# Attention phase: PSUM banks divided anew between the row-maximum scores and the probability-times-value output, with a finer output copy

A Trainium2 kernel in raw Bass, reviewed for correctness before it was run.

## The reference

~~~python
import numpy as np
import jax
import jax.numpy as jnp
def _softmax(x, axis=-1):
    return jax.nn.softmax(x, axis=axis)
def _gelu(x):
    return jax.nn.gelu(x, approximate=True)
def _silu(x):
    return jax.nn.silu(x)
def _sigmoid(x):
    return jax.nn.sigmoid(x)
def _layernorm(x, axis=-1, eps=1e-05):
    m = jnp.mean(x, axis=axis, keepdims=True)
    v = jnp.var(x, axis=axis, keepdims=True)
    return (x - m) / jnp.sqrt(v + eps)
def _scatter_add(tgt, idx, src, axis=0):
    return tgt.at[idx].add(src)
def _segment_sum(src, seg, n):
    return jax.ops.segment_sum(src, seg, n)
kernel_name = 'mk_seq_postln_d1_jaxref_r8_49c300'
def setup_inputs(seed: int=0):
    np.random.seed(seed)
    _w = jnp.asarray
    def _L0_attn_setup():
        import math
        import jax, jax.numpy as jnp
        import numpy as np
        D_MODEL = 128
        NUM_HEADS = 16
        HEAD_DIM = D_MODEL // NUM_HEADS
        B, T = (4, 256)
        def _get_slopes(n_heads: int) -> np.ndarray:
            def pow2_slopes(n):
                start = 2 ** (-2 ** (-(math.log2(n) - 3)))
                return [start * start ** i for i in range(n)]
            if math.log2(n_heads).is_integer():
                return np.array(pow2_slopes(n_heads), dtype=np.float32)
            closest = 2 ** math.floor(math.log2(n_heads))
            slopes = pow2_slopes(closest)
            slopes += pow2_slopes(2 * closest)[0::2][:n_heads - closest]
            return np.array(slopes[:n_heads], dtype=np.float32)
        key = jax.random.key(seed)
        ks = jax.random.split(key, 6)
        init = 0.02
        return {'x': jax.random.normal(ks[0], (B, T, D_MODEL), dtype=jnp.float32), 'wq': jax.random.normal(ks[1], (D_MODEL, D_MODEL), dtype=jnp.float32) * init, 'wk': jax.random.normal(ks[2], (D_MODEL, D_MODEL), dtype=jnp.float32) * init, 'wv': jax.random.normal(ks[3], (D_MODEL, D_MODEL), dtype=jnp.float32) * init, 'wo': jax.random.normal(ks[4], (D_MODEL, D_MODEL), dtype=jnp.float32) * init, 'bo': jnp.zeros((D_MODEL,), dtype=jnp.float32)}
    _L0_attn_in = _L0_attn_setup()
    def _L0_ffn_setup():
        import jax, jax.numpy as jnp
        import numpy as np
        D_IN, D_HID = (128, 512)
        def _ternary(key, shape):
            return jax.random.randint(key, shape, -1, 2).astype(jnp.float32)
        def _tlin(x, w, s):
            return jnp.einsum('bsi,oi->bso', x, w) * s
        key = jax.random.key(seed)
        ks = jax.random.split(key, 12)
        inv = lambda fan: 1.0 / np.sqrt(fan).astype(np.float32)
        return {'x': jax.random.normal(ks[0], (4, 256, D_IN), dtype=jnp.float32), 'w1_w': _ternary(ks[1], (D_HID, D_IN)), 'w1_s': jax.random.uniform(ks[2], (D_HID,), dtype=jnp.float32) * inv(D_IN), 'w2_w': _ternary(ks[3], (D_HID, D_IN)), 'w2_s': jax.random.uniform(ks[4], (D_HID,), dtype=jnp.float32) * inv(D_IN), 'h1_w': _ternary(ks[5], (D_HID, D_HID)), 'h1_s': jax.random.uniform(ks[6], (D_HID,), dtype=jnp.float32) * inv(D_HID), 'h2_w': _ternary(ks[7], (D_HID, D_HID)), 'h2_s': jax.random.uniform(ks[8], (D_HID,), dtype=jnp.float32) * inv(D_HID), 'w3_w': _ternary(ks[9], (D_IN, D_HID)), 'w3_s': jax.random.uniform(ks[10], (D_IN,), dtype=jnp.float32) * inv(D_HID)}
    _L0_ffn_in = _L0_ffn_setup()
    _d = {'L0_attn_x': _L0_attn_in['x'], 'L0_attn_wq': _L0_attn_in['wq'], 'L0_attn_wk': _L0_attn_in['wk'], 'L0_attn_wv': _L0_attn_in['wv'], 'L0_attn_wo': _L0_attn_in['wo'], 'L0_attn_bo': _L0_attn_in['bo'], 'L0_ffn_w1_w': _L0_ffn_in['w1_w'], 'L0_ffn_w1_s': _L0_ffn_in['w1_s'], 'L0_ffn_w2_w': _L0_ffn_in['w2_w'], 'L0_ffn_w2_s': _L0_ffn_in['w2_s'], 'L0_ffn_h1_w': _L0_ffn_in['h1_w'], 'L0_ffn_h1_s': _L0_ffn_in['h1_s'], 'L0_ffn_h2_w': _L0_ffn_in['h2_w'], 'L0_ffn_h2_s': _L0_ffn_in['h2_s'], 'L0_ffn_w3_w': _L0_ffn_in['w3_w'], 'L0_ffn_w3_s': _L0_ffn_in['w3_s']}
    _x0 = _d['L0_attn_x']
    _d['L0_attn_x'] = jax.random.normal(jax.random.fold_in(jax.random.key(seed), 1), (32, 256, 128), dtype=_x0.dtype)
    del _x0
    return _d
def reference(L0_attn_x, L0_attn_wq, L0_attn_wk, L0_attn_wv, L0_attn_wo, L0_attn_bo, L0_ffn_w1_w, L0_ffn_w1_s, L0_ffn_w2_w, L0_ffn_w2_s, L0_ffn_h1_w, L0_ffn_h1_s, L0_ffn_h2_w, L0_ffn_h2_s, L0_ffn_w3_w, L0_ffn_w3_s):
    def _L0_attn_ref(x, wq, wk, wv, wo, bo):
        import math
        import jax, jax.numpy as jnp
        import numpy as np
        D_MODEL = 128
        NUM_HEADS = 16
        HEAD_DIM = D_MODEL // NUM_HEADS
        B, T = (4, 256)
        def _get_slopes(n_heads: int) -> np.ndarray:
            def pow2_slopes(n):
                start = 2 ** (-2 ** (-(math.log2(n) - 3)))
                return [start * start ** i for i in range(n)]
            if math.log2(n_heads).is_integer():
                return np.array(pow2_slopes(n_heads), dtype=np.float32)
            closest = 2 ** math.floor(math.log2(n_heads))
            slopes = pow2_slopes(closest)
            slopes += pow2_slopes(2 * closest)[0::2][:n_heads - closest]
            return np.array(slopes[:n_heads], dtype=np.float32)
        Bx, Tx, _ = x.shape
        H, Dh = (NUM_HEADS, HEAD_DIM)
        scale = math.sqrt(Dh)
        q = (x @ wq.T).reshape(Bx, Tx, H, Dh).transpose(0, 2, 1, 3)
        k = (x @ wk.T).reshape(Bx, Tx, H, Dh).transpose(0, 2, 1, 3)
        v = (x @ wv.T).reshape(Bx, Tx, H, Dh).transpose(0, 2, 1, 3)
        attn = jnp.einsum('bhqd,bhkd->bhqk', q, k) / scale
        pos = jnp.arange(Tx)
        dist = -jnp.abs(pos[None, :] - pos[:, None]).astype(jnp.float32)
        slopes = jnp.asarray(_get_slopes(H))
        attn = attn + slopes[None, :, None, None] * dist[None, None, :, :]
        attn = jax.nn.softmax(attn, axis=-1)
        out = jnp.einsum('bhqk,bhkd->bhqd', attn, v)
        out = out.transpose(0, 2, 1, 3).reshape(Bx, Tx, H * Dh)
        return out @ wo.T + bo
    def _L0_ffn_ref(x, w1_w, w1_s, w2_w, w2_s, h1_w, h1_s, h2_w, h2_s, w3_w, w3_s):
        import jax, jax.numpy as jnp
        import numpy as np
        D_IN, D_HID = (128, 512)
        def _ternary(key, shape):
            return jax.random.randint(key, shape, -1, 2).astype(jnp.float32)
        def _tlin(x, w, s):
            return jnp.einsum('bsi,oi->bso', x, w) * s
        h = jax.nn.silu(_tlin(x, w1_w, w1_s)) * _tlin(x, w2_w, w2_s)
        h = jax.nn.gelu(_tlin(h, h1_w, h1_s), approximate=False)
        h = jax.nn.gelu(_tlin(h, h2_w, h2_s), approximate=False)
        return _tlin(h, w3_w, w3_s)
    x = L0_attn_x
    x = _layernorm(x + _L0_attn_ref(x, L0_attn_wq, L0_attn_wk, L0_attn_wv, L0_attn_wo, L0_attn_bo), axis=-1)
    x = _layernorm(x + _L0_ffn_ref(x, L0_ffn_w1_w, L0_ffn_w1_s, L0_ffn_w2_w, L0_ffn_w2_s, L0_ffn_h1_w, L0_ffn_h1_s, L0_ffn_h2_w, L0_ffn_h2_s, L0_ffn_w3_w, L0_ffn_w3_s), axis=-1)
    return x
_drawn_inputs = setup_inputs
def setup_inputs(seed=0):
    import zlib
    import numpy as np
    out = dict(_drawn_inputs(seed))
    spreads = {'L0_attn_bo': (0.0, 0.1)}
    factors = {'L0_attn_wq': 8.0,
     'L0_attn_wk': 8.0,
     'L0_attn_wv': 5.463,
     'L0_attn_wo': 5.554,
     'L0_ffn_w1_w': 8.0,
     'L0_ffn_w1_s': 8.0,
     'L0_ffn_w2_w': 8.0,
     'L0_ffn_w2_s': 8.0,
     'L0_ffn_h1_w': 8.0,
     'L0_ffn_h1_s': 8.0,
     'L0_ffn_h2_w': 8.0,
     'L0_ffn_h2_s': 8.0,
     'L0_ffn_w3_w': 8.0,
     'L0_ffn_w3_s': 8.0}
    for name, (base, spread) in spreads.items():
        noise = np.random.default_rng([zlib.crc32(name.encode()), seed]).standard_normal(out[name].shape)
        drawn = base * np.exp(spread * noise) if base else spread * noise
        out[name] = jnp.asarray(drawn.astype(out[name].dtype))
    for name, factor in factors.items():
        out[name] = (out[name] * factor).astype(out[name].dtype)
    return out
~~~

## The kernel before

This version passed the check below.

Parts that the change does not touch are left out, as marked.

~~~python
from contextlib import ExitStack
import numpy as np
import concourse.bass as bass
from concourse import mybir
F32 = mybir.dt.float32
F32R = mybir.dt.float32r
BF16 = mybir.dt.bfloat16
ACT = mybir.ActivationFunctionType
ALU = mybir.AluOpType
AX_X = mybir.AxisListType.X
AX_XY = mybir.AxisListType.XY
P = 128
BATCH = 32
SEQ = 256
D = 128
HEADS = 16
DH = D // HEADS
BLK = SEQ // P
HALF = HEADS // 2
GROUP = 4
VCOLS = 32
HID = 512
KT = HID // P
CHUNK = 512
CB = CHUNK // P
CHUNKS = BATCH * SEQ // CHUNK
EPS = 1e-5
N_PIECES = 8
DMA = 16
STACK = 3 * DH
MROW = P - 2
KA = MROW
STEPS_T = (MROW - STACK - 4) // BLK
CORNER = P - STEPS_T
QH, QL, KH, KL = range(4)
def slopes():
    start = 2.0 ** (-2.0 ** (-(np.log2(HEADS) - 3)))
    return [float(np.float32(start * start ** i)) for i in range(HEADS)]
def runs(n_or_value):
    return not isinstance(n_or_value, int) or n_or_value > 0
def wait(eng, sem, value):
    if runs(value):
        eng.wait_ge(sem, value)
def wait_apart(eng, sem, value, passed):
    wait(eng, sem, value)
    if not isinstance(value, int):
        eng.sem_inc(passed, 1)
def live(index, count):
    return not isinstance(index, int) or 0 <= index < count
def drive(eng, step, first, loop_from, loop_to, last, unroll):
    for t in range(first, loop_from):
        step(t, t % 2)
    with eng.Fori(0, (loop_to - loop_from) // unroll, 1) as i:
        for u in range(unroll):
            step(i * unroll + (loop_from + u), (loop_from + u) % 2)
    for t in range(loop_to, last + 1):
        step(t, t % 2)
def attention(nc, wts, x, xT, wqT, wkT, wvT, woT, bo, qscale, ident, corner, rows, x1_dram, qk_dram, raw_w, lo_max):
    slope = slopes()
    with ExitStack() as ctx:
        def sb(name, shape, dt=F32):
            return ctx.enter_context(nc.sbuf_tensor(name, shape, dt))
        def sem(name):
            return ctx.enter_context(nc.semaphore(name))
        wq_sb, wk_sb, wv_sb, wo_sb = (sb(n, [P, D]) for n in ("wq_sb", "wk_sb", "wv_sb", "wo_sb"))
        bo_sb = sb("bo_sb", [P, D])
        qscale_sb = sb("qscale_sb", [P, 1])
        id_sb = sb("id_sb", [P, P])
        idb_sb = sb("idb_sb", [P, P], BF16)
        corner_f = sb("corner_f", [P, CORNER])
        corner_sb = sb("corner_sb", [P, BLK, CORNER], BF16)
        rows_sb = sb("rows_sb", [P, 2, SEQ])
        minus_half = sb("minus_half", [P, BLK])
        qk_stack = [sb(f"qk_stack{i}", [P, 2, HEADS, SEQ], F32R) for i in range(2)]
        q_stack, k_stack = ([tile[:, n, :, :] for tile in qk_stack] for n in range(2))
        probs = sb("probs", [P, HALF, BLK * SEQ])
        v_aug = [sb(f"v_aug{i}", [P, BLK, HEADS, VCOLS]) for i in range(2)]
        xT_sb = [sb(f"xT_sb{i}", [P, SEQ]) for i in range(2)]
        qk_sb = sb("qk_sb", [P, 4, SEQ], F32R)
        x_sb = [sb(f"x_sb{i}", [P, BLK, D]) for i in range(2)]
        xb_sb = [sb(f"xb_sb{i}", [P, BLK, D]) for i in range(2)]
        negmax = sb("negmax", [P, 2, HALF, BLK])
        mrow_hi = [sb(f"mrow_hi{i}", [BLK * HALF, P], F32R) for i in range(2)]
        mrow_lo = [sb(f"mrow_lo{i}", [BLK * HALF, P], F32R) for i in range(2)]
        o_sb = sb("o_sb", [P, HEADS // GROUP, SEQ])
        recip = sb("recip", [P, BLK, HEADS])
        o_norm = sb("o_norm", [P, BLK, D])
        oT_sb = sb("oT_sb", [P, SEQ])
        res = [sb(f"res{i}", [P, BLK, D]) for i in range(2)]
        bn6 = sb("bn6", [P, BLK, 6])
        meanvar = [sb(f"meanvar{i}", [P, BLK, 2]) for i in range(2)]
        vareps = sb("vareps", [P, BLK])
        rstd = sb("rstd", [P, BLK])
        x1_sb = [sb(f"x1_sb{i}", [P, BLK, D]) for i in range(2)]
        raw = sb("raw", [P, 2, 2, HID])
        ps_a = [ctx.enter_context(nc.psum_tensor(f"ps_a{i}", [P, 512], F32)) for i in range(2)]
        ps_b = [ctx.enter_context(nc.psum_tensor(f"ps_b{i}", [P, 512], F32)) for i in range(2)]
        ps_o = [ctx.enter_context(nc.psum_tensor(f"ps_o{i}", [P, 512], F32)) for i in range(2)]
        ps_m = [ctx.enter_context(nc.psum_tensor(f"ps_m{i}", [P, 512], F32)) for i in range(2)]
        passed = {e: sem(f"passed_{e}") for e in ("sp", "dve", "pool")}
        qk_const_landed = sem("qk_const_landed")
        const_landed = sem("const_landed")
        const_set = sem("const_set")
        rows_landed = sem("rows_landed")
        rows_laid = sem("rows_laid")
        v_laid = sem("v_laid")
        xT_landed, x_landed = sem("xT_landed"), sem("x_landed")
        qk_done, qk_hi, qk_lo = sem("qk_done"), sem("qk_hi"), sem("qk_lo")
        spilled = sem("spilled")
        stacked = [sem(f"stacked{i}") for i in range(2)]
        v_done, v_copied = sem("v_done"), sem("v_copied")
        scores_a, max_done = sem("scores_a"), sem("max_done")
        mT_done, m_hi, m_lo = sem("mT_done"), sem("m_hi"), sem("m_lo")
        m_landed = [sem(f"m_landed{i}") for i in range(2)]
        scores_b, exp_done = sem("scores_b"), sem("exp_done")
        pv_done, o_copied = sem("pv_done"), sem("o_copied")
        o_turned, recip_done, normed = sem("o_turned"), sem("recip_done"), sem("normed")
        oT_done, oT_copied = sem("oT_done"), sem("oT_copied")
        wo_done, res_done = sem("wo_done"), sem("res_done")
        bn_done, stats_done = sem("bn_done"), sem("stats_done")
        eps_done, rstd_done = sem("eps_done"), sem("rstd_done")
        xb_done, x1_done, x1_stored = sem("xb_done"), sem("x1_done"), sem("x1_stored")
        raw_landed, raw_split = [sem(f"raw_landed{i}") for i in range(2)], sem("raw_split")
        raw_hi, lo_seen = sem("raw_hi"), sem("lo_seen")
        pieces = []
        for (hi, lo), src in zip(wts, raw_w):
            kt = hi.shape[1]
            for a in range(0, kt, 2):
                pieces.append((hi[:, a:min(a + 2, kt), :], lo[:, a:min(a + 2, kt), :],
                               src[:, a:min(a + 2, kt), :]))
        piece_step = [-2, -2, -1, -1, 0, 0, 1, 1]
        assert len(pieces) == N_PIECES == len(piece_step)
        def raw_piece(n):
            return raw[:, n % 2, 0:pieces[n][2].shape[1], 0:pieces[n][2].shape[2]]
        N_CONST, N_QK_CONST = 5, 3
        STEPS = dict(first=-2, loop_from=3, loop_to=BATCH - 3, last=BATCH, unroll=2)
        FIRST = STEPS["first"]
        block = ctx.enter_context(nc.Block())
        @block.sync
        def _(sp):
# ... lines 141 to 148 left out
            sp.dma_start(x_sb[0][:], x[0].rearrange("(a p) d -> p a d", p=P)).then_inc(x_landed, DMA)
            def stack(b, par, hf):
                heads = slice(hf * HALF, (hf + 1) * HALF)
                sp.dma_start(qk_stack[par][0:STACK, :, heads, :].bitcast(F32),
                             qk_dram[par, :, :, :, heads, :].rearrange("n r d h t -> (r d) n h t")).then_inc(stacked[hf], DMA)
            def spill(par):
                src = qk_sb[:].bitcast(F32)
                flat = qk_dram[par].rearrange("n r d h t -> (d h) (n r) t")
                sp.dma_start(flat[:, 1:5, :], src).then_inc(spilled, DMA)
                sp.dma_start(flat[:, 0:6:5, :], src[:, QH:KL:KH, :]).then_inc(spilled, DMA)
            def max_rows(b, par, hf):
                wait_apart(sp, m_lo, b * 2 + hf + 1, passed["sp"])
                for r, src in enumerate((mrow_hi[hf], mrow_lo[hf])):
                    dst = q_stack[par][MROW + r:MROW + r + 1, hf * HALF:(hf + 1) * HALF, :]
                    sp.dma_start(dst.bitcast(F32).rearrange("p h (b q) -> p (h b) q", b=BLK),
                                 src[:].bitcast(F32)).then_inc(m_landed[hf], DMA)
            def step(t, s):
                if live(t + 1, BATCH):
                    wait_apart(sp, spilled, (t + 2) * 2 * DMA, passed["sp"])
                    wait_apart(sp, scores_b, t * HEADS, passed["sp"])
                    stack(t + 1, 1 - s, 1)
                if live(t, BATCH):
                    max_rows(t, s, 1)
                if live(t - 2, BATCH):
                    wait_apart(sp, x1_done, t - 1, passed["sp"])
                    wait_apart(sp, x1_stored, (t - 2) * DMA, passed["sp"])
                    sp.dma_start(x1_dram[t - 2], x1_sb[s][:]).then_inc(x1_stored, DMA)
                if live(t + 3, BATCH) and live(t + 1, BATCH):
                    wait_apart(sp, v_done, t + 2, passed["sp"])
                    wait_apart(sp, xT_landed, (t + 3) * DMA, passed["sp"])
                    sp.dma_start(xT_sb[1 - s][:], xT[t + 3]).then_inc(xT_landed, DMA)
                if live(t + 2, BATCH):
                    wait_apart(sp, qk_lo, (t + 2) * 2 + 2, passed["sp"])
                    if live(t, BATCH):
                        wait_apart(sp, stacked[0], (t + 1) * DMA, passed["sp"])
                        wait_apart(sp, stacked[1], (t + 1) * DMA, passed["sp"])
                    spill(s)
                    wait_apart(sp, spilled, (t + 3) * 2 * DMA, passed["sp"])
                    if live(t, BATCH):
                        wait_apart(sp, scores_b, t * HEADS + HALF, passed["sp"])
                    if isinstance(t, int) and t < 0:
                        sp.wait_ge(rows_laid, 2 * (t + 3))
                    stack(t + 2, s, 0)
                if live(t + 1, BATCH):
                    max_rows(t + 1, 1 - s, 0)
                if live(t + 1, BATCH) and live(t, BATCH):
                    wait_apart(sp, xb_done, t, passed["sp"])
                    wait_apart(sp, x_landed, (t + 1) * DMA, passed["sp"])
                    sp.dma_start(x_sb[1 - s][:], x[t + 1].rearrange("(a p) d -> p a d", p=P)).then_inc(x_landed, DMA)
            drive(sp, step, **STEPS)
            sp.wait_ge(x1_done, BATCH)
            sp.wait_ge(x1_stored, (BATCH - 1) * DMA)
            sp.dma_start(x1_dram[BATCH - 1], x1_sb[(BATCH - 1) % 2][:]).then_inc(x1_stored, DMA)
            sp.wait_ge(x1_stored, BATCH * DMA)
        @block.tensor
        def _(pe):
            def add_corner(ps):
                out = ps[:].rearrange("p (b c) -> p b c", c=P)[:, 0:4:3, STEPS_T:P]
                return pe.matmul(out, idb_sb[:], corner_sb[:], start=False, stop=True, skip_group_check=True)
            def score_max(b, par, h):
                if h % HALF == 0:
                    wait(pe, stacked[h // HALF], (b + 1) * DMA)
                wait(pe, max_done, b * HEADS + h - 1)
                ps = ps_a[h % 2]
                for qb in range(BLK):
                    pe.matmul(ps[:, qb * SEQ:(qb + 1) * SEQ], q_stack[par][0:KA, h, qb * P:(qb + 1) * P],
                              k_stack[par][0:KA, h, :], start=(qb == 0), stop=False, skip_group_check=True)
            def score_exp(b, par, h):
                if h % HALF == 0:
                    wait(pe, m_landed[h // HALF], (b + 1) * 2 * DMA)
                wait(pe, exp_done, b * HEADS + h - 1)
                ps = ps_b[h % 2]
                for kb in range(BLK):
                    pe.matmul(ps[:, kb * SEQ:(kb + 1) * SEQ], k_stack[par][:, h, kb * P:(kb + 1) * P],
                              q_stack[par][:, h, :], start=(kb == 0), stop=False, skip_group_check=True)
            def pv(b, par, j):
                if j == 0:
                    wait(pe, v_copied, b + 1)
                wait(pe, exp_done, b * HEADS + GROUP * (j + 1))
                if j % 2 == 0:
                    wait(pe, o_copied, b * 2 + j // 2 - 1)
                for kb in range(BLK):
                    for g in range(GROUP):
                        h = j * GROUP + g
                        mm = pe.matmul(ps_o[j // 2][VCOLS * g:VCOLS * (g + 1), (j % 2) * SEQ:(j % 2 + 1) * SEQ],
                                       v_aug[par][:, kb, h, :], probs[:, h % HALF, kb * SEQ:(kb + 1) * SEQ],
                                       start=(kb == 0), stop=(kb == BLK - 1), skip_group_check=True)
                mm.then_inc(pv_done, 1)
            def turn_max(b, hf):
                wait(pe, max_done, b * HEADS + (hf + 1) * HALF)
                pe.transpose(ps_m[0][0:BLK * HALF, 0:P], negmax[:, hf, :, :].rearrange("p h a -> p (h a)"),
                             id_sb[:]).then_inc(mT_done, 1)
            def turn_o(b, qb):
                wait(pe, o_copied, b * 2 + 2)
                for j in range(HEADS // GROUP):
                    mm = pe.transpose(ps_m[qb][:, j * P:(j + 1) * P], o_sb[:, j, qb * P:(qb + 1) * P], id_sb[:])
                mm.then_inc(o_turned, 1)
            def step(t, s):
                if isinstance(t, int) and t == FIRST + 1:
                    pe.wait_ge(const_landed, N_CONST * DMA)
                    pe.wait_ge(const_set, 2)
                for k in range(HEADS):
                    if live(t + 1, BATCH):
                        score_max(t + 1, 1 - s, k)
                    if live(t, BATCH):
                        score_exp(t, s, k)
                    if live(t + 1, BATCH):
                        add_corner(ps_a[k % 2]).then_inc(scores_a, 1)
                    if live(t, BATCH):
                        add_corner(ps_b[k % 2]).then_inc(scores_b, 1)
                        if k >= 5 and k % GROUP == 1:
                            pv(t, s, k // GROUP - 1)
                    if k == 1 and live(t - 1, BATCH):
                        pv(t - 1, 1 - s, 3)
                    if k == 1 and live(t, BATCH):
                        wait(pe, m_lo, t * 2 + 1)
                        turn_max(t, 1)
                    if k == 2 and live(t + 1, BATCH):
                        wait(pe, xT_landed, (t + 2) * DMA)
                        if live(t - 2, BATCH):
                            wait(pe, res_done, t - 1)
                        elif live(t, BATCH):
                            wait(pe, v_copied, t + 1)
                        for tb in range(BLK):
                            mm = pe.matmul(ps_m[1][:, tb * D:(tb + 1) * D], xT_sb[1 - s][:, tb * P:(tb + 1) * P], wv_sb[:],
                                           start=True, stop=True)
                        mm.then_inc(v_done, 1)
                    if k == 3 and live(t + 2, BATCH):
                        wait(pe, xT_landed, (t + 3) * DMA)
                        if live(t, BATCH):
                            wait(pe, m_lo, t * 2 + 2)
                        else:
                            wait(pe, qk_lo, (t + 1) * 2 + 2)
                        if isinstance(t, int) and t == FIRST:
                            pe.wait_ge(qk_const_landed, N_QK_CONST * DMA)
                        for n, w in enumerate((wq_sb, wk_sb)):
                            mm = pe.matmul(ps_m[0][:, n * SEQ:(n + 1) * SEQ], w[:], xT_sb[s][:], start=True, stop=True)
                        mm.then_inc(qk_done, 1)
                    if k == 6 and live(t - 1, BATCH):
                        if live(t + 2, BATCH):
                            wait(pe, qk_lo, (t + 2) * 2 + 2)
                        elif live(t, BATCH):
                            wait(pe, m_lo, t * 2 + 2)
                        else:
                            wait(pe, normed, (t - 2) * 2 + 1)
                        turn_o(t - 1, 0)
                    if k == 7 and live(t - 1, BATCH):
                        if live(t + 1, BATCH):
                            wait(pe, v_copied, t + 2)
                        else:
                            wait(pe, res_done, t - 1)
                        turn_o(t - 1, 1)
                    if k == 10 and live(t - 1, BATCH):
                        wait(pe, normed, (t - 1) * 2 + 2)
                        for qb in range(BLK):
                            mm = pe.transpose(ps_m[1][:, qb * P:(qb + 1) * P], o_norm[:, qb, :], id_sb[:])
                        mm.then_inc(oT_done, 1)
                    if k == 9 and live(t + 1, BATCH):
                        if live(t - 1, BATCH):
                            wait(pe, normed, (t - 1) * 2 + 1)
                        else:
                            wait(pe, qk_lo, (t + 2) * 2 + 2)
                        turn_max(t + 1, 0)
                    if k == 12 and live(t - 1, BATCH):
                        wait(pe, oT_copied, t)
                        for qb in range(BLK):
                            mm = pe.matmul(ps_m[1][:, qb * D:(qb + 1) * D], oT_sb[:, qb * P:(qb + 1) * P], wo_sb[:],
                                           start=True, stop=True)
                        mm.then_inc(wo_done, 1)
            drive(pe, step, **STEPS)
        @block.scalar
        def _(act):
            def max_hi(b, hf):
                wait(act, mT_done, b * 2 + hf + 1)
                wait(act, m_landed[hf], b * 2 * DMA)
                nc.scalar.activation(mrow_hi[hf][:], ps_m[0][0:BLK * HALF, 0:P], ACT.Copy).then_inc(m_hi, 1)
            def copy_o(b, hf):
                wait(act, pv_done, b * 4 + hf * 2 + 2)
                wait(act, o_turned, b * 2)
                nc.scalar.activation(o_sb[:, 2 * hf:2 * hf + 2, :].rearrange("p j t -> p (j t)"), ps_o[hf][:],
                                     ACT.Copy).then_inc(o_copied, 1)
            def step(t, s):
                for k in range(HEADS):
                    if live(t, BATCH):
                        wait(act, scores_b, t * HEADS + k + 1)
                        if k % GROUP == 0:
                            wait(act, pv_done, t * 4 + k // GROUP - 1)
                        nc.scalar.activation(probs[:, k % HALF, :], ps_b[k % 2][:], ACT.Exp,
                                             scale=slope[k]).then_inc(exp_done, 1)
                    if k == 1 and live(t, BATCH):
                        max_hi(t, 1)
                    if k == 2 and live(t - 1, BATCH):
                        copy_o(t - 1, 1)
                    if k == 3 and live(t + 1, BATCH):
                        wait(act, v_done, t + 2)
                        wait(act, pv_done, t * 4)
                        if isinstance(t, int) and t < 1:
                            act.wait_ge(v_laid, 4)
                        nc.scalar.activation(v_aug[1 - s][:, :, :, 0:DH],
                                             ps_m[1][:, 0:BLK * D].rearrange("p (a h d) -> p a h d", a=BLK, d=DH),
                                             ACT.Copy).then_inc(v_copied, 1)
                    if k == 4 and live(t + 2, BATCH):
                        wait(act, qk_done, t + 3)
                        wait(act, spilled, (t + 2) * 2 * DMA)
                        nc.scalar.activation(qk_sb[:, QH, :], ps_m[0][:, 0:SEQ], ACT.Copy,
                                             scale=qscale_sb[:, 0:1]).then_inc(qk_hi, 1)
                        nc.scalar.activation(qk_sb[:, KH, :], ps_m[0][:, SEQ:2 * SEQ], ACT.Copy).then_inc(qk_hi, 1)
                    if k == 10 and live(t + 1, BATCH):
                        max_hi(t + 1, 0)
                    if k == 10 and live(t - 1, BATCH):
                        wait(act, oT_done, t)
                        wait(act, wo_done, t - 1)
                        nc.scalar.activation(oT_sb[:], ps_m[1][:, 0:SEQ], ACT.Copy).then_inc(oT_copied, 1)
                    if k == 12 and live(t, BATCH):
                        copy_o(t, 0)
                if isinstance(t, int):
                    for n, at in enumerate(piece_step):
                        if at == t:
                            act.wait_ge(raw_landed[n % 2], (n // 2 + 1) * DMA)
                            nc.scalar.activation(pieces[n][0], raw_piece(n), ACT.Copy).then_inc(raw_hi, 1)
                    if t == FIRST:
                        nc.scalar.activation(qk_stack[1][:, 1, :, :],
                                             rows_sb[:, 1, :].unsqueeze(1).broadcast_to([P, HEADS, SEQ]),
                                             ACT.Copy).then_inc(rows_laid, 1)
            act.wait_ge(rows_landed, DMA)
            nc.scalar.activation(qk_stack[0][:, 1, :, :], rows_sb[:, 1, :].unsqueeze(1).broadcast_to([P, HEADS, SEQ]),
                                 ACT.Copy).then_inc(rows_laid, 1)
            act.wait_ge(qk_const_landed, N_QK_CONST * DMA)
            drive(act, step, **STEPS)
        @block.vector
        def _(dve):
            dve.wait_ge(rows_landed, DMA)
            nc.vector.tensor_copy(qk_stack[0][:, 0, :, :], rows_sb[:, 0, :].unsqueeze(1).broadcast_to([P, HEADS, SEQ])
                                  ).then_inc(rows_laid, 1)
            dve.wait_ge(const_landed, N_CONST * DMA)
            nc.vector.tensor_copy(idb_sb[:], id_sb[:]).then_inc(const_set, 1)
            nc.vector.tensor_copy(corner_sb[:], corner_f[:].unsqueeze(1).broadcast_to([P, BLK, CORNER])).then_inc(const_set, 1)
            def max_lo(b, hf):
                wait(dve, m_hi, b * 2 + hf + 1)
                nc.vector.tensor_tensor(mrow_lo[hf][:], ps_m[0][0:BLK * HALF, 0:P], mrow_hi[hf][:].bitcast(F32),
                                        ALU.subtract).then_inc(m_lo, 1)
            def normalise(b, qb):
                quad = ps_m[qb][:].rearrange("p (h c) -> p h c", c=VCOLS)
                wait(dve, o_turned, b * 2 + qb + 1)
                nc.vector.reciprocal(recip[:, qb, :], quad[:, :, DH]).then_inc(recip_done, 1)
                wait(dve, oT_done, b)
                wait(dve, recip_done, b * 2 + qb + 1)
                nc.vector.tensor_tensor(o_norm[:, qb, :].rearrange("p (h d) -> p h d", d=DH), quad[:, :, 0:DH],
                                        recip[:, qb, :].unsqueeze(2).broadcast_to([P, HEADS, DH]),
                                        ALU.mult).then_inc(normed, 1)
            def step(t, s):
                for k in range(HEADS):
                    if live(t + 1, BATCH):
                        wait(dve, scores_a, (t + 1) * HEADS + k + 1)
                        if k % HALF == 0:
                            wait(dve, mT_done, (t + 1) * 2 + k // HALF - 1)
                        nc.vector.tensor_reduce(negmax[:, k // HALF, k % HALF, :],
                                                ps_a[k % 2][:].rearrange("p (b c) -> p b c", b=BLK), AX_X, ALU.max,
                                                negate=True).then_inc(max_done, 1)
                    if k == 2 and live(t, BATCH):
                        max_lo(t, 1)
                    if k == 5 and live(t + 2, BATCH):
                        wait(dve, qk_hi, (t + 3) * 2)
                        nc.vector.scalar_tensor_tensor(
                            out=qk_sb[:, QL, :], in0=ps_m[0][:, 0:SEQ], scalar=qscale_sb[:, 0:1],
                            in1=qk_sb[:, QH, :].bitcast(F32), op0=ALU.mult, op1=ALU.subtract).then_inc(qk_lo, 1)
                        nc.vector.tensor_tensor(qk_sb[:, KL, :], ps_m[0][:, SEQ:2 * SEQ], qk_sb[:, KH, :].bitcast(F32),
                                                ALU.subtract).then_inc(qk_lo, 1)
                    if k in (7, 8) and live(t - 1, BATCH):
                        normalise(t - 1, k - 7)
                    if k == 10 and live(t + 1, BATCH):
                        max_lo(t + 1, 0)
                    if k == 13 and live(t - 1, BATCH):
                        wait(dve, wo_done, t)
                        wait(dve, xb_done, t)
                        wait(dve, x1_done, t - 2)
                        r = res[1 - s]
                        nc.vector.tensor_tensor(r[:].rearrange("p a d -> p (a d)"), ps_m[1][:, 0:BLK * D],
                                                xb_sb[1 - s][:].rearrange("p a d -> p (a d)"), ALU.add).then_inc(res_done, 1)
                    if k == 14 and live(t - 1, BATCH):
                        wait(dve, res_done, t)
                        for a in range(BLK):
                            nc.vector.bn_stats(bn6[:, a, :], res[1 - s][:, a, :]).then_inc(bn_done, 1)
                    if k == 15 and live(t - 1, BATCH):
                        wait_apart(dve, bn_done, t * BLK, passed["dve"])
                        for a in range(BLK):
                            nc.vector.bn_aggr(meanvar[1 - s][:, a, :], bn6[:, a, :]).then_inc(stats_done, 1)
                if isinstance(t, int):
                    for n, at in enumerate(piece_step):
                        if at == t:
                            hi, lo, _ = pieces[n]
                            dve.wait_ge(raw_hi, n + 1)
                            nc.vector.tensor_tensor(lo, raw_piece(n), hi.bitcast(F32), ALU.subtract).then_inc(raw_split, 1)
                            dve.wait_ge(raw_split, n + 1)
                            nc.vector.tensor_reduce(lo_max[:, n:n + 1], lo.bitcast(F32), AX_XY, ALU.max,
                                                    apply_absolute_value=True).then_inc(lo_seen, 1)
                    if t == FIRST:
                        nc.vector.tensor_copy(qk_stack[1][:, 0, :, :],
                                              rows_sb[:, 0, :].unsqueeze(1).broadcast_to([P, HEADS, SEQ])
                                              ).then_inc(rows_laid, 1)
            drive(dve, step, **STEPS)
        @block.gpsimd
        def _(pool):
            for i in range(2):
                nc.gpsimd.memset(v_aug[i][:, :, :, DH + 1:VCOLS], 0.0).then_inc(v_laid, 1)
                nc.gpsimd.memset(v_aug[i][:, :, :, DH:DH + 1], 1.0).then_inc(v_laid, 1)
            nc.gpsimd.memset(minus_half[:], -0.5).then_inc(eps_done, 1)
# ... lines 456 to 482 left out
def ffn(nc, wts, scales, ident, x1_dram, out, lo_max):
    (w1h, w1l), (w2h, w2l), (h1h, h1l), (h2h, h2l), (w3h, w3l) = wts
    with ExitStack() as ctx:
        def sb(name, shape, dt=F32):
            return ctx.enter_context(nc.sbuf_tensor(name, shape, dt))
        def sem(name):
            return ctx.enter_context(nc.semaphore(name))
# ... lines 490 to 512 left out
        ps_r = [ctx.enter_context(nc.psum_tensor(f"ps_r{i}", [P, 512], F32)) for i in range(4)]
        ps_s = [ctx.enter_context(nc.psum_tensor(f"ps_s{i}", [P, 512], F32)) for i in range(2)]
        ps_y = ctx.enter_context(nc.psum_tensor("ps_y", [P, 512], F32))
        ps_x = ctx.enter_context(nc.psum_tensor("ps_x", [P, 512], F32))
# ... lines 517 to 528 left out
        STEPS = dict(first=-2, loop_from=3, loop_to=CHUNKS - 3, last=CHUNKS, unroll=1)
        FIRST = STEPS["first"]
        block = ctx.enter_context(nc.Block())
        def tokens(dram, c):
            return dram[c].rearrange("a p d -> p a d")
        x1_c = x1_dram.rearrange("(c n) p a d -> c p n a d", n=CHUNK // SEQ)
        out_c = out.rearrange("(c n) (a p) d -> c p n a d", n=CHUNK // SEQ, p=P)
        NB = CHUNK // SEQ
# ... lines 537 to 563 left out
        def _(pe):
            def product(ps, o, wh, wl, ah, al, kt, ready=None):
                for k in range(kt):
                    if ready is not None:
                        ready(k)
                    w_hi = wh[:, k, o * P:(o + 1) * P]
                    a_hi, a_lo = (ah[:, k, :], al[:, k, :]) if kt > 1 else (ah[:], al[:])
                    pe.matmul(ps[:], w_hi, a_hi, start=(k == 0), stop=False)
                    if wl is not None:
                        pe.matmul(ps[:], wl[:, k, o * P:(o + 1) * P], a_hi, start=False, stop=False)
                    mm = pe.matmul(ps[:], w_hi, a_lo, start=False, stop=(k == kt - 1))
                return mm
            def step(c, s, lows):
                if live(c, CHUNKS):
# ... lines 578 to 593 left out
                if live(c + 2, CHUNKS):
# ... lines 595 to 598 left out
                    for a in range(CB):
                        mm = pe.transpose(ps_x[:, a * P:(a + 1) * P], x_in[:, a, :], id_sb[:])
                    mm.then_inc(xT_done, 1)
                if live(c - 1, CHUNKS):
                    wait(pe, y_copied, c)
                    for a in range(CB):
                        mm = pe.transpose(ps_y[:, a * P:(a + 1) * P], y_sb[:, a * P:(a + 1) * P], id_sb[:])
                    mm.then_inc(y_turned, 1)
                if live(c, CHUNKS):
                    for o in range(KT):
# ... lines 609 to 625 left out
        def _(act):
# ... lines 627 to 635 left out
            def step(c, s):
# ... lines 637 to 639 left out
                if live(c - 1, CHUNKS):
                    wait(act, l4_done, c)
                    wait(act, y_turned, c - 1)
                    nc.scalar.activation(y_sb[:], ps_y[:], ACT.Copy, scale=sc3[:, 0:1]).then_inc(y_copied, 1)
                if live(c + 1, CHUNKS):
                    for o in range(KT):
# ... lines 646 to 649 left out
                if live(c + 2, CHUNKS):
                    wait(act, xT_done, c + 3)
                    wait(act, up_in, (c + 2) * KT)
                    nc.scalar.activation(xh[:], ps_x[:], ACT.Copy).then_inc(x_hi, 1)
                if live(c, CHUNKS):
                    wait(act, g2_lo, (c + 1) * KT)
# ... lines 656 to 659 left out
        def _(dve):
# ... lines 661 to 700 left out
            dve.wait_ge(lo_counted, 1)
            nc.vector.tensor_reduce(flag[:], ps_y[0:1, 0:N_PIECES], AX_X, ALU.max).then_inc(flag_set, 1)
            drive(dve, step, **STEPS)
        @block.gpsimd
# ... lines 705 to 720 left out
def build(nc, a, out):
    x1_dram = nc.dram_tensor("x1_scratch", [BATCH, P, BLK, D], F32, kind="Internal").ap()
    qk_dram = nc.dram_tensor("qk_scratch", [2, 2, 3, DH, HEADS, SEQ], F32, kind="Internal").ap()
    with ExitStack() as ctx:
        wts = []
        for name, kt, n in (("w1", 1, HID), ("w2", 1, HID), ("h1", KT, HID), ("h2", KT, HID), ("w3", KT, D)):
            wts.append(tuple(ctx.enter_context(nc.sbuf_tensor(f"{name}_{part}", [P, kt, n], F32R)) for part in ("hi", "lo")))
        lo_max = ctx.enter_context(nc.sbuf_tensor("lo_max", [P, N_PIECES], F32))
# ... lines 729 to 733 left out
def bias_rows():
# ... lines 735 to 747 left out
    rows[MROW:, 1] = 1.0
    return rows
def shape_constants():
    i = np.arange(CORNER, dtype=np.float32)
    corner = np.zeros((P, CORNER), np.float32)
    corner[STEPS_T:, :] = 2.0 * np.minimum(i[:, None], i[None, :])
    qscale = np.tile(1.0 / (np.array(slopes()) * np.sqrt(float(DH))), DH).astype(np.float32)
    return {
        "qscale": qscale.reshape(P, 1),
        "ident": np.eye(P, dtype=np.float32),
# ... lines 758 to 760 left out
def by_feature(w):
    return w.reshape(HEADS, DH, D).transpose(1, 0, 2).reshape(D, D).T
def kernel(**inputs):
    import concourse.bacc as bacc
# ... lines 765 to 777 left out
    for name, value in laid.items():
        value = np.ascontiguousarray(value)
        arrays[f"in_{name}"] = value
        operands[name] = nc.dram_tensor(f"in_{name}", value.shape, mybir.dt.from_np(value.dtype), kind="ExternalInput").ap()
    out = nc.dram_tensor("out_0", (BATCH, SEQ, D), F32, kind="ExternalOutput").ap()
    build(nc, operands, out)
    r = run_bass_kernel_spmd(nc, [arrays], core_ids=[0])
    return r.results[0]["out_0"]
~~~

## The change

The row-maximum scores get a third PSUM bank, so that the tensor engine can run further ahead of the vector engine's reductions. `A_BANK` assigns the banks over 16 heads, and `a_released` gives the `max_done` count that frees each one. The bank comes from the attention output: `ps_o` shrinks to one bank whose two halves alternate between groups of four heads. The scalar engine now copies each group out on its own, so `o_copied` rises four times per batch element instead of twice.

~~~diff
--- before.py
+++ after.py
@@ -44,8 +44,12 @@
 def wait_apart(eng, sem, value, passed):
     wait(eng, sem, value)
     if not isinstance(value, int):
         eng.sem_inc(passed, 1)
+A_BANK = [h % 3 for h in range(HEADS - 1)] + [1]
+def a_released(b, h):
+    before = [g for g in range(h - HEADS, h) if A_BANK[g % HEADS] == A_BANK[h]][-1]
+    return b * HEADS + before + 1
 def live(index, count):
     return not isinstance(index, int) or 0 <= index < count
 def drive(eng, step, first, loop_from, loop_to, last, unroll):
     for t in range(first, loop_from):
@@ -92,11 +96,11 @@
         vareps = sb("vareps", [P, BLK])
         rstd = sb("rstd", [P, BLK])
         x1_sb = [sb(f"x1_sb{i}", [P, BLK, D]) for i in range(2)]
         raw = sb("raw", [P, 2, 2, HID])
-        ps_a = [ctx.enter_context(nc.psum_tensor(f"ps_a{i}", [P, 512], F32)) for i in range(2)]
+        ps_a = [ctx.enter_context(nc.psum_tensor(f"ps_a{i}", [P, 512], F32)) for i in range(3)]
         ps_b = [ctx.enter_context(nc.psum_tensor(f"ps_b{i}", [P, 512], F32)) for i in range(2)]
-        ps_o = [ctx.enter_context(nc.psum_tensor(f"ps_o{i}", [P, 512], F32)) for i in range(2)]
+        ps_o = ctx.enter_context(nc.psum_tensor("ps_o", [P, 2, SEQ], F32))
         ps_m = [ctx.enter_context(nc.psum_tensor(f"ps_m{i}", [P, 512], F32)) for i in range(2)]
         passed = {e: sem(f"passed_{e}") for e in ("sp", "dve", "pool")}
         qk_const_landed = sem("qk_const_landed")
         const_landed = sem("const_landed")
@@ -207,10 +211,10 @@
                 return pe.matmul(out, idb_sb[:], corner_sb[:], start=False, stop=True, skip_group_check=True)
             def score_max(b, par, h):
                 if h % HALF == 0:
                     wait(pe, stacked[h // HALF], (b + 1) * DMA)
-                wait(pe, max_done, b * HEADS + h - 1)
-                ps = ps_a[h % 2]
+                wait(pe, max_done, a_released(b, h))
+                ps = ps_a[A_BANK[h]]
                 for qb in range(BLK):
                     pe.matmul(ps[:, qb * SEQ:(qb + 1) * SEQ], q_stack[par][0:KA, h, qb * P:(qb + 1) * P],
                               k_stack[par][0:KA, h, :], start=(qb == 0), stop=False, skip_group_check=True)
             def score_exp(b, par, h):
@@ -224,23 +228,22 @@
             def pv(b, par, j):
                 if j == 0:
                     wait(pe, v_copied, b + 1)
                 wait(pe, exp_done, b * HEADS + GROUP * (j + 1))
-                if j % 2 == 0:
-                    wait(pe, o_copied, b * 2 + j // 2 - 1)
+                wait(pe, o_copied, b * 4 + j - 1)
                 for kb in range(BLK):
                     for g in range(GROUP):
                         h = j * GROUP + g
-                        mm = pe.matmul(ps_o[j // 2][VCOLS * g:VCOLS * (g + 1), (j % 2) * SEQ:(j % 2 + 1) * SEQ],
+                        mm = pe.matmul(ps_o[VCOLS * g:VCOLS * (g + 1), j % 2, :],
                                        v_aug[par][:, kb, h, :], probs[:, h % HALF, kb * SEQ:(kb + 1) * SEQ],
                                        start=(kb == 0), stop=(kb == BLK - 1), skip_group_check=True)
                 mm.then_inc(pv_done, 1)
             def turn_max(b, hf):
                 wait(pe, max_done, b * HEADS + (hf + 1) * HALF)
                 pe.transpose(ps_m[0][0:BLK * HALF, 0:P], negmax[:, hf, :, :].rearrange("p h a -> p (h a)"),
                              id_sb[:]).then_inc(mT_done, 1)
             def turn_o(b, qb):
-                wait(pe, o_copied, b * 2 + 2)
+                wait(pe, o_copied, b * 4 + 4)
                 for j in range(HEADS // GROUP):
                     mm = pe.transpose(ps_m[qb][:, j * P:(j + 1) * P], o_sb[:, j, qb * P:(qb + 1) * P], id_sb[:])
                 mm.then_inc(o_turned, 1)
             def step(t, s):
@@ -252,9 +255,9 @@
                         score_max(t + 1, 1 - s, k)
                     if live(t, BATCH):
                         score_exp(t, s, k)
                     if live(t + 1, BATCH):
-                        add_corner(ps_a[k % 2]).then_inc(scores_a, 1)
+                        add_corner(ps_a[A_BANK[k]]).then_inc(scores_a, 1)
                     if live(t, BATCH):
                         add_corner(ps_b[k % 2]).then_inc(scores_b, 1)
                         if k >= 5 and k % GROUP == 1:
                             pv(t, s, k // GROUP - 1)
@@ -321,13 +324,13 @@
             def max_hi(b, hf):
                 wait(act, mT_done, b * 2 + hf + 1)
                 wait(act, m_landed[hf], b * 2 * DMA)
                 nc.scalar.activation(mrow_hi[hf][:], ps_m[0][0:BLK * HALF, 0:P], ACT.Copy).then_inc(m_hi, 1)
-            def copy_o(b, hf):
-                wait(act, pv_done, b * 4 + hf * 2 + 2)
-                wait(act, o_turned, b * 2)
-                nc.scalar.activation(o_sb[:, 2 * hf:2 * hf + 2, :].rearrange("p j t -> p (j t)"), ps_o[hf][:],
-                                     ACT.Copy).then_inc(o_copied, 1)
+            def copy_o(b, j):
+                wait(act, pv_done, b * 4 + j + 1)
+                if j == 0:
+                    wait(act, o_turned, b * 2)
+                nc.scalar.activation(o_sb[:, j, :], ps_o[:, j % 2, :], ACT.Copy).then_inc(o_copied, 1)
             def step(t, s):
                 for k in range(HEADS):
                     if live(t, BATCH):
                         wait(act, scores_b, t * HEADS + k + 1)
@@ -337,9 +340,9 @@
                                              scale=slope[k]).then_inc(exp_done, 1)
                     if k == 1 and live(t, BATCH):
                         max_hi(t, 1)
                     if k == 2 and live(t - 1, BATCH):
-                        copy_o(t - 1, 1)
+                        copy_o(t - 1, 3)
                     if k == 3 and live(t + 1, BATCH):
                         wait(act, v_done, t + 2)
                         wait(act, pv_done, t * 4)
                         if isinstance(t, int) and t < 1:
@@ -358,10 +361,10 @@
                     if k == 10 and live(t - 1, BATCH):
                         wait(act, oT_done, t)
                         wait(act, wo_done, t - 1)
                         nc.scalar.activation(oT_sb[:], ps_m[1][:, 0:SEQ], ACT.Copy).then_inc(oT_copied, 1)
-                    if k == 12 and live(t, BATCH):
-                        copy_o(t, 0)
+                    if k in (7, 11, 15) and live(t, BATCH):
+                        copy_o(t, (k - 7) // GROUP)
                 if isinstance(t, int):
                     for n, at in enumerate(piece_step):
                         if at == t:
                             act.wait_ge(raw_landed[n % 2], (n // 2 + 1) * DMA)
@@ -402,9 +405,9 @@
                         wait(dve, scores_a, (t + 1) * HEADS + k + 1)
                         if k % HALF == 0:
                             wait(dve, mT_done, (t + 1) * 2 + k // HALF - 1)
                         nc.vector.tensor_reduce(negmax[:, k // HALF, k % HALF, :],
-                                                ps_a[k % 2][:].rearrange("p (b c) -> p b c", b=BLK), AX_X, ALU.max,
+                                                ps_a[A_BANK[k]][:].rearrange("p (b c) -> p b c", b=BLK), AX_X, ALU.max,
                                                 negate=True).then_inc(max_done, 1)
                     if k == 2 and live(t, BATCH):
                         max_lo(t, 1)
                     if k == 5 and live(t + 2, BATCH):
~~~

## The check

The check is the build for the chip, then a run in the instruction-level simulator with its race detector on. The run must end, and the outputs must be finite and agree with the reference within bounds. The ways it can end:

A. it passes
B. a data race: two accesses to the same memory (SBUF, PSUM or DRAM) that nothing orders, a PSUM bank conflict among them
C. a semaphore race: a wait that different increments can meet, or an increment or clear that is not ordered with a wait and can change what the wait sees
D. deadlock or hang: instructions wait on each other for ever, whether the build finds the cycle, the simulator stops, or the run times out
E. NaN or inf turns up in an output or on the way
F. wrong values: finite, but they differ from the reference by more than the check allows
G. a read of memory that was never written or still holds another tile's data, or an access out of bounds
H. the build refuses the kernel: no space, an operand or instruction that the hardware rules do not allow, or a check of the builder such as low-precision accumulation
I. the chip stops the program with an error

## The review, before the run

**Bank budget.** `ps_a` 3, `ps_b` 2, `ps_o` [P, 2, 256] F32 (exactly 2 KiB) 1 and `ps_m` 2 make eight banks. The build has room.

**`ps_a` rotation.** `A_BANK` is 0,1,2 repeated over heads 0–14, then 1 for head 15.
- Head 15 follows head 13 in bank 1, and `a_released` gives 16b+14.
- Across the seam, head 0 follows head 12 (16b-3), head 1 follows head 15 (16b), and head 2 follows head 14 (16b-1).
- Each value is the count at which the last reduction of that bank has ended. `score_max`, `add_corner` and `tensor_reduce` all index through `A_BANK`.
- No wait is stricter than before, so no new cycle arises here. The non-positive values for b=0 are plain ints and `runs` skips them.

**`o_copied` counts.** The scalar order is copy 3 of t-1 at k=2, then copies 0, 1, 2 of t at k=7, 11, 15. The sequence is therefore 4b+j+1.
- `pv` waits for 4b+j-1, which is copy j-2, the last reader of the same half.
- `turn_o` waits for 4b+4, which is all four copies.
- The last step still makes `copy_o(31, 3)`. By address and count this is right.

**`o_sb` reuse.** Only j=0 waits for `o_turned`. Copies 1–3 follow it on the scalar engine, and both turns of b-1 are then done. Safe.

**Deadlock.** At k=7 the scalar engine waits for `o_turned` 2t, from PE's k=7. That needs copy 3 (scalar k=2), `v_copied` (scalar k=3) and `qk_lo` (from scalar k=4). All are earlier, so there is no cycle.

**Written bits and shapes.** A `start` in one half clears that quadrant's bits over the whole bank, but the other half's sum is finished and its data stay. The old layout did the same. Each `pv` fills 4×32 partitions × 256 columns, so no copy reads unwritten bytes. Shapes are [32,256] for the product and [128,256] for the copy. Arithmetic is unchanged.

**Least trusted: `ps_o` as one bank.** The wait `wait(pe, o_copied, b * 4 + j - 1)` guards the half, not the bank. While `pv(j)` writes half j%2, `copy_o(j-1)` may still be reading the other half of the same bank in all four quadrants. The page PSUM — Partial Sum Buffer of the Trainium skill says a TensorE write beside a ScalarE read in one bank and quadrant collides even at disjoint columns, and must be guarded by bank.

Another chain would have to order them. Take batch t, j=1:
- Scalar order is exp 7, `copy_o(t, 0)`, exp 8.
- PE issues `pv(t, 1)` at k=9 after `score_exp` 9, whose wait is `exp_done` 16t+8: exp 7 is finished, the copy perhaps not.
- `pv` itself waits for `exp_done` 16t+8 again, and for `o_copied` 4t, which is copy 3 of t-1.
- The first later PE wait that implies the copy is `score_exp` 10 (exp 8), after `pv(t, 1)`.
- `score_max` 9 waits only for the reduction of head 6, and the turns at k=6 and k=7 precede the copy.

So copy 0 and `pv` 1 are unordered. The same holds for copy 1 against `pv` 2 (exp 11 only) and copy 2 against `pv` 3 in the next step (exp 15 only).

In the other direction there is order, since each copy waits for its own `pv_done`. Copy 3 of t-1 at k=2 is safe against `pv(t, 0)`: `pv` needs exp 3 of t, which follows that copy on the scalar engine.

The earlier version put groups 0–1 and 2–3 in separate banks and waited for a bank's copy before writing it again, so it had no such pair. An `o_copied` wait of 4b+j in `pv` would order the pair, at the cost of the overlap.

A race detector that judges PSUM by bank should report this at batch 0, `pv` 1 against copy 0. If it compares only bytes, the version passes.

Chances: A 23, B 69, C 2, D 2, E 0.5, F 1, G 0.5, H 1, I 1.

Forecast: B

## The result

The version failed with a data race.

~~~text
PsumBankConflict: PSUM bank conflict (core 0): PE WRITE(ps_o) and the earlier Activation READ(ps_o) both use PSUM bank 5, partitions 0-31, and nothing orders them: the earlier instruction is Activation instruction #25 and engine PE is only synchronized with Activation instructions through #24. Two engines may not access one 2048-byte PSUM bank within the same 32-partition quadrant at the same time, reads included and whether or not their bytes overlap (here partitions 0-127 on Activation and 0-31 on PE): the bank is one single-ported RAM per partition and the hardware does not arbitrate. On trn2 the NEFF runs to completion and NRT reports TRAINIUM_NC_ERROR_TYPE_PSUM_COLLISION (NRT_EXEC_COMPLETED_WITH_ERR, code 1004), a colliding read can return corrupted data and a colliding Activation or DVE write is mostly dropped; measured for every pairing of a PE write, an Activation read or write and a DVE read or write in one block, clean across quadrants and across banks. Order the two with a semaphore wait, or put them on different banks. (neuron-cc's scheduler fences such pairs, in a pass concourse does not run; Tile serializes the accesses to each PSUM bank.)
Prior Instruction I-2251 : ACT Activation wait:S[pv_done]>=1 out=[dt.float32@o_sb_set:[[1024, 128], [1, 256]]] in=[dt.float32@ps_o_set:[[512, 128], [1, 256]], 0, 1, 0] func=ActivationFunctionType.Copy  update:S[o_copied]++1
Current Instruction I-565 :  PE Matmult wait:S[exp_done]>=8 out=[dt.float32@ps_o_set+256:[[512, 32], [1, 256]]] in=[dt.float32@probs_set+2048:[[4096, 128], [1, 256]], dt.float32@v_aug0_set+128:[[1024, 128], [1, 32]]] start_tensor_calc=True stop_tensor_calc=False tile_size=(128, 32) tile_position=(0, 0) 
~~~

## The repair

A later version passed the same check. Against the failing version:

~~~diff
--- before.py
+++ after.py
@@ -223,32 +223,33 @@
                 wait(pe, exp_done, b * HEADS + h - 1)
                 ps = ps_b[h % 2]
                 for kb in range(BLK):
                     pe.matmul(ps[:, kb * SEQ:(kb + 1) * SEQ], k_stack[par][:, h, kb * P:(kb + 1) * P],
                               q_stack[par][:, h, :], start=(kb == 0), stop=False, skip_group_check=True)
             def pv(b, par, j):
                 if j == 0:
                     wait(pe, v_copied, b + 1)
                 wait(pe, exp_done, b * HEADS + GROUP * (j + 1))
-                wait(pe, o_copied, b * 4 + j - 1)
+                if j % 2 == 0:
+                    wait(pe, o_copied, b * 2 + j // 2)
                 for kb in range(BLK):
                     for g in range(GROUP):
                         h = j * GROUP + g
                         mm = pe.matmul(ps_o[VCOLS * g:VCOLS * (g + 1), j % 2, :],
                                        v_aug[par][:, kb, h, :], probs[:, h % HALF, kb * SEQ:(kb + 1) * SEQ],
                                        start=(kb == 0), stop=(kb == BLK - 1), skip_group_check=True)
                 mm.then_inc(pv_done, 1)
             def turn_max(b, hf):
                 wait(pe, max_done, b * HEADS + (hf + 1) * HALF)
                 pe.transpose(ps_m[0][0:BLK * HALF, 0:P], negmax[:, hf, :, :].rearrange("p h a -> p (h a)"),
                              id_sb[:]).then_inc(mT_done, 1)
             def turn_o(b, qb):
-                wait(pe, o_copied, b * 4 + 4)
+                wait(pe, o_copied, b * 2 + 2)
                 for j in range(HEADS // GROUP):
                     mm = pe.transpose(ps_m[qb][:, j * P:(j + 1) * P], o_sb[:, j, qb * P:(qb + 1) * P], id_sb[:])
                 mm.then_inc(o_turned, 1)
             def step(t, s):
                 if isinstance(t, int) and t == FIRST + 1:
                     pe.wait_ge(const_landed, N_CONST * DMA)
                     pe.wait_ge(const_set, 2)
                 for k in range(HEADS):
                     if live(t + 1, BATCH):
@@ -319,35 +320,34 @@
                                            start=True, stop=True)
                         mm.then_inc(wo_done, 1)
             drive(pe, step, **STEPS)
         @block.scalar
         def _(act):
             def max_hi(b, hf):
                 wait(act, mT_done, b * 2 + hf + 1)
                 wait(act, m_landed[hf], b * 2 * DMA)
                 nc.scalar.activation(mrow_hi[hf][:], ps_m[0][0:BLK * HALF, 0:P], ACT.Copy).then_inc(m_hi, 1)
-            def copy_o(b, j):
-                wait(act, pv_done, b * 4 + j + 1)
-                if j == 0:
-                    wait(act, o_turned, b * 2)
-                nc.scalar.activation(o_sb[:, j, :], ps_o[:, j % 2, :], ACT.Copy).then_inc(o_copied, 1)
+            def copy_o(b, hf):
+                wait(act, pv_done, b * 4 + hf * 2 + 2)
+                wait(act, o_turned, b * 2)
+                nc.scalar.activation(o_sb[:, 2 * hf:2 * hf + 2, :], ps_o[:], ACT.Copy).then_inc(o_copied, 1)
             def step(t, s):
                 for k in range(HEADS):
                     if live(t, BATCH):
                         wait(act, scores_b, t * HEADS + k + 1)
                         if k % GROUP == 0:
                             wait(act, pv_done, t * 4 + k // GROUP - 1)
                         nc.scalar.activation(probs[:, k % HALF, :], ps_b[k % 2][:], ACT.Exp,
                                              scale=slope[k]).then_inc(exp_done, 1)
                     if k == 1 and live(t, BATCH):
                         max_hi(t, 1)
                     if k == 2 and live(t - 1, BATCH):
-                        copy_o(t - 1, 3)
+                        copy_o(t - 1, 1)
                     if k == 3 and live(t + 1, BATCH):
                         wait(act, v_done, t + 2)
                         wait(act, pv_done, t * 4)
                         if isinstance(t, int) and t < 1:
                             act.wait_ge(v_laid, 4)
                         nc.scalar.activation(v_aug[1 - s][:, :, :, 0:DH],
                                              ps_m[1][:, 0:BLK * D].rearrange("p (a h d) -> p a h d", a=BLK, d=DH),
                                              ACT.Copy).then_inc(v_copied, 1)
                     if k == 4 and live(t + 2, BATCH):
@@ -356,20 +356,20 @@
                         nc.scalar.activation(qk_sb[:, QH, :], ps_m[0][:, 0:SEQ], ACT.Copy,
                                              scale=qscale_sb[:, 0:1]).then_inc(qk_hi, 1)
                         nc.scalar.activation(qk_sb[:, KH, :], ps_m[0][:, SEQ:2 * SEQ], ACT.Copy).then_inc(qk_hi, 1)
                     if k == 10 and live(t + 1, BATCH):
                         max_hi(t + 1, 0)
                     if k == 10 and live(t - 1, BATCH):
                         wait(act, oT_done, t)
                         wait(act, wo_done, t - 1)
                         nc.scalar.activation(oT_sb[:], ps_m[1][:, 0:SEQ], ACT.Copy).then_inc(oT_copied, 1)
-                    if k in (7, 11, 15) and live(t, BATCH):
-                        copy_o(t, (k - 7) // GROUP)
+                    if k == 10 and live(t, BATCH):
+                        copy_o(t, 0)
                 if isinstance(t, int):
                     for n, at in enumerate(piece_step):
                         if at == t:
                             act.wait_ge(raw_landed[n % 2], (n // 2 + 1) * DMA)
                             nc.scalar.activation(pieces[n][0], raw_piece(n), ACT.Copy).then_inc(raw_hi, 1)
                     if t == FIRST:
                         nc.scalar.activation(qk_stack[1][:, 1, :, :],
                                              rows_sb[:, 1, :].unsqueeze(1).broadcast_to([P, HEADS, SEQ]),
                                              ACT.Copy).then_inc(rows_laid, 1)
~~~

## Which parts matter

Each of these was run through the same check:

- only the part of the repair at lines 328 to 332 (from `def copy_o(b, j):`) of the failing version: was refused by the build ("IndexError: slice (Some(4), Some(6), None) for dimension 1 is out of range [0, 4] for [128, 4, 256] /   line 379, in _: drive(act, step, **STEPS) /   line 56, in drive: step(t, t % 2)")
- only the part of the repair at lines 365 to 366 (from `if k in (7, 11, 15) and live(t, BATCH):`) of the failing version: deadlocked ("DeadlockException: Deadlock detected! / simulate(): machine quiescent with 52 timeline(s) still parked — deadlock: /   core 0 I-110: parked on SemWait { wait: SyncWait { sync_type: semaphore, id: 123, ant_name: Some("m_lo"), wait_mode: sem_ge_imm, wait_value: Some(4), wait_reg: None }, receive_overhead_ns: 0 }")
- the repair without its part at lines 232 to 232 (from `wait(pe, o_copied, b * 4 + j - 1)`) of the failing version: deadlocked ("DeadlockException: Deadlock detected! / simulate(): machine quiescent with 52 timeline(s) still parked — deadlock: /   core 0 I-110: parked on SemWait { wait: SyncWait { sync_type: semaphore, id: 123, ant_name: Some("m_lo"), wait_mode: sem_ge_imm, wait_value: Some(4), wait_reg: None }, receive_overhead_ns: 0 }")
- the repair without its part at lines 245 to 245 (from `wait(pe, o_copied, b * 4 + 4)`) of the failing version: deadlocked ("DeadlockException: Deadlock detected! / simulate(): machine quiescent with 33 timeline(s) still parked — deadlock: /   core 0 I-122: parked on SemWait { wait: SyncWait { sync_type: semaphore, id: 126, ant_name: Some("scores_b"), wait_mode: sem_ge_imm, wait_value: Some(24), wait_reg: None }, receive_overhead_ns: 0 }")
- the repair without its part at lines 328 to 332 (from `def copy_o(b, j):`) of the failing version: produced NaN or inf ("NonfiniteError: ps_m0 has 1024 nan elements, 50%")
- the repair without its part at lines 344 to 344 (from `copy_o(t - 1, 3)`) of the failing version: was refused by the build ("IndexError: slice (Some(6), Some(8), None) for dimension 1 is out of range [0, 4] for [128, 4, 256] /   line 380, in _: drive(act, step, **STEPS) /   line 56, in drive: step(t, t % 2)")

## Why

**The fault.** The change puts all four head groups of the attention output into one PSUM bank and gives it a wait that protects only half of it. `ps_o` became `[P, 2, SEQ]`, exactly one 2 KiB bank. Group j writes half `j % 2` over all four quadrants, and `copy_o(b, j)` reads half `j % 2` over 128 partitions. The guard `wait(pe, o_copied, b * 4 + j - 1)` counts up to copy j-2, the last reader of the same half. For j = 1 to 3, nothing makes group j wait for copy j-1, which reads the other half of the same bank.

**How the message arises.**
- The read waits for `pv_done` >= 1. From `b * 4 + j + 1` that is b=0, j=0: `copy_o(0, 0)`, input offset 0.
- The write goes to `ps_o_set+256`, half 1. Its `probs` offset 2048 is head 4 times 512, and its `v_aug0` offset 128 is head 4 times 32. So it is the first matmul of `pv(0, par, 1)`, with g=0 and kb=0.
- Its `o_copied` value is 0 + 1 - 1 = 0, which `runs` drops. Only `exp_done` >= 8 remains, met by exp 7.
- On the scalar engine `copy_o(0, 0)` stands right after exp 7. The tool says the same: PE is synchronized through #24, and the copy is #25.

Copy 1 against `pv` 2 and copy 2 against `pv` 3 have the same shape. The simulator stopped at the first pair, so no run shows those two.

**The repair.** It cures the fault. The bank now changes hands as a whole.
- `copy_o(b, hf)` waits for `pv_done` 4b+2hf+2, so both halves are written before it reads them.
- `pv` at even j waits for `o_copied` 2b + j//2, the copy just before it. At odd j it needs no wait, since the earlier copy has ended and the next cannot start before that group ends.

The overlap of one group's product with the previous group's copy is given up.

**The parts.** The other lines make copies and counts agree, and the runs show they go together.
- The whole-bank copy alone is called with hf=2, giving slice 4:6. The repair with line 344 left at `copy_o(t - 1, 3)` gives slice 6:8. The build refuses both.
- Leaving line 232 unrepaired deadlocks. In PE's code `pv(0, ·, 3)` stands at k=1 of step 1, before `turn_max(1, 1)`. On the scalar engine `copy_o(0, 1)` stands at k=2 of step 1. PE waits at `pv` 3 for `o_copied` 2; that copy waits for `pv_done` 4, which `pv` 3 would raise. The printed `m_lo` >= 4 lies downstream, behind `turn_max(1, 1)`.
- Changing only lines 365 to 366 reaches the same cycle, since just two copies per batch are left.
- Leaving line 245 unrepaired makes `turn_o(0, 0)` at k=6 of step 1 wait for a count of 4. Only 2 can be reached, because `pv(1, ·, 1)` stands later, at k=9. PE has then raised `scores_b` to 23, and the message shows a wait for 24.
- Leaving the old `copy_o` body fills only `o_sb` groups 0 and 1. The other two are never written, which fits the 50% NaN in `ps_m0`.

`A_BANK`, `a_released` and the third `ps_a` bank are untouched by the repair and passed with it, so the fault does not lie in them.

**Not settled.** Placing copy 0 at k=10 instead of the earlier k=12 was not run separately. A narrower change, keeping four copies and waiting for 4b+j in `pv`, orders the pair by the counts and shows no cycle in code order; not run.

## On a chip

Yes, it can do harm wherever the two accesses overlap in time. The Trainium skill's page PSUM — Partial Sum Buffer reports a TensorE write beside a ScalarE read in one bank and quadrant as a collision measured on trn2, even at disjoint columns: the run ends with status 1004 and the reader mostly gets wrong data, here the copy into `o_sb`. How often the two would meet in this kernel on a chip is not shown.

## The review in hindsight

The review was right and named the very pair that the tool reported: "batch 0, `pv` 1 against copy 0". The deciding step was "guards the half, not the bank", followed by a search for any other chain that could order the two. That search placed `copy_o(t, 0)` between exp 7 and exp 8 on the scalar engine. It then found that every PE wait up to `pv(t, 1)` reaches no further than exp 7.

The message confirms this to the instruction: the write carries only `exp_done` >= 8, and PE is one scalar instruction short of the copy. The 23 left on A rested on whether the detector compares banks or bytes, and the message says bytes need not overlap.

The review's own remedy, a wait of 4b+j, was not the one taken and was not run. No step that the run contradicts stands in it.

## What to carry to other kernels

When two PSUM buffers are merged into one bank, redo every wait by bank and quadrant: a count that frees the half to be written says nothing about another engine still reading the other half. For each access, read or write, find the last access by each other engine anywhere in that bank, reads included, then check that some wait reaches that very instruction and not the one before it. When the number of increments per trip changes, recount every wait on that semaphore with it; here each half-done repair that was run deadlocked, failed to build or gave NaN.
